# A change to a kernel

A Trainium2 kernel in raw Bass. Each change is traced through the code before it is run; then its result is given, and at the end why.

## The inputs

From the reference program:

~~~python
kernel_name = 'mk_perceiver_d1_seqx_r8_c4ef7a'
~~~

The reference program's inputs, by name, type and shape:

~~~text
x: float32 [32, 64, 128]
ctx_1024: float32 [32, 128, 128]
mask_SxS2_ik0: int32 [64, 128]
L0_xattn_Wq: float32 [128, 128]
L0_xattn_bq: float32 [128]
L0_xattn_Wk: float32 [128, 128]
L0_xattn_bk: float32 [128]
L0_xattn_Wv: float32 [128, 128]
L0_xattn_bv: float32 [128]
L0_xattn_Wo: float32 [128, 128]
L0_xattn_bo: float32 [128]
L0_attn_A: float32 [32]
L0_attn_Wb: float32 [128, 32]
L0_attn_bb: float32 [32]
L0_attn_Wc: float32 [32, 128]
L0_attn_bc: float32 [128]
L0_attn_Wd: float32 [128, 128]
L0_attn_bd: float32 [128]
L0_attn_Wdelta: float32 [128, 32]
L0_attn_bdelta: float32 [32]
L0_ffn_routers: float32 [4, 128, 16]
L0_ffn_W1: float32 [16, 128, 512]
L0_ffn_W2: float32 [16, 512, 128]
~~~

## The kernel

This version passes the check below. Parts that the changes do not touch are left out, as marked.

~~~python
from contextlib import ExitStack
import concourse.bass as bass
from concourse import mybir
P = 128
F32 = mybir.dt.float32
BF16 = mybir.dt.bfloat16
I32 = mybir.dt.int32
ACT = mybir.ActivationFunctionType
ALU = mybir.AluOpType
AX = mybir.AxisListType.X
EPS = 1e-5
MASKED = -1e30
HEADS = 16
def ds(start, size):
    return bass.ds(start, size)
def perceiver_block(nc, x, ctx, mask, Wq, bq, Wk, bk, Wv, bv, Wo, bo, A, Wb, bb, Wc, bc, Wd, bd,
                    Wdelta, bdelta, routers, W1, W2, out):
    B, S, D = x.shape
# ... lines 19 to 21 left out
    L, _, E = routers.shape
    FF = W1.shape[2]
    N = B * S
    NT = N // P
# ... lines 26 to 29 left out
    PIECES = NT + E - 1
    PC = 32
    FC = FF // P
    FIRST = 4
    ADDED = NT - 6
    PARTS = [(0, 4), (4, 7), (7, 10), (10, 13), (13, 16)]
    HALVES = [(0, 8), (8, 16)]
    assert D == P and T == P and S * 2 == P and NG == 4 and E == 16 and L % 2 == 0
# ... lines 38 to 43 stand in the diff
    out_rows = out.rearrange("b s d -> (b s) d")
    out_t = out_rows.rearrange("(t p) d -> p t d", p=P)
    def col(v):
        return v.rearrange("(n a) -> n a", a=1)
    with ExitStack() as stack:
        def sb(name, shape, dt=F32):
            return stack.enter_context(nc.sbuf_tensor(name, shape, dt))
        def sem(name):
            return stack.enter_context(nc.semaphore(name))
        banks = [stack.enter_context(nc.psum_tensor(f"bank{i}", [P, 512], F32)) for i in range(8)]
        wq, wk, wv, wo, wd = (sb(n, [P, D]) for n in ("wq", "wk", "wv", "wo", "wd"))
# ... lines 55 to 61 stand in the diff
        bdl4, bb4, a4 = sb("bdl4", [P, 1]), sb("bb4", [P, 1]), sb("a4", [P, 1])
        a_tmp = sb("a_tmp", [P, 4])
        ident = sb("ident", [P, P])
# ... lines 65 to 76 left out
        iota_j = sb("iota_j", [P, PC])
# ... lines 78 to 80 left out
        sorted_pos = sb("sorted_pos", [P, NT])
# ... lines 82 to 84 left out
        cur = sb("cur", [P, NT, D])
        curT = sb("curT", [P, N])
# ... lines 87 to 97 left out
        bvr2 = sb("bvr2", [P, BT * D])
        vm = sb("vm", [P, 3, BT * 4, 160])
        nmax = sb("nmax", [P, 4, 4])
        pp = sb("pp", [P, 4, 512])
        ppT = sb("ppT", [P, 4, 512])
# ... lines 103 to 106 left out
        ex, eq, nth, rk = (sb(n, [P, 256]) for n in ("ex", "eq", "nth", "rk"))
        ohb = sb("ohb", [P, 256], BF16)
        nmx, mx, sm, place, hop, counts, ends, shift = (
            sb(n, [P, 16]) for n in ("nmx", "mx", "sm", "place", "hop", "counts", "ends", "shift"))
# ... lines 111 to 118 stand in the diff
        vals = sb("vals", [P, NT, 2], BF16)
# ... lines 120 to 128 stand in the diff
        pcmp = sb("pcmp", [1, PC, E - 1])
        pexp, pexp_tile = sb("pexp", [1, PC]), sb("pexp_tile", [1, PC])
        piece_expert = sb("piece_expert", [1, PC], I32)
# ... lines 132 to 147 stand in the diff
        scored = [sem(f"scored{r}") for r in range(4)]
        x2_gathered = [sem(f"x2_gathered{t}") for t in range(NT)]
        gathered = [sem(f"gathered{t}") for t in range(NT)]
# ... lines 151 to 154 left out
        later_weights = [
            (wdl[:], Wdelta), (wb[:], Wb), (wd[:], Wd), (rt[:], routers.rearrange("l d e -> d l e")),
# ... lines 157 to 161 left out
        W_LATER = 16 * len(later_weights)
        assert len(later_weights) <= 3 * (NT - 4)
        def each_tile(body):
            for t in range(NT):
                body(t, t % 2, first=t == 0, last=t == NT - 1)
        def parts(r):
            return HALVES if r == 0 else PARTS
        def nth_part(r, b):
            return b + 1 + (0 if r == 0 else len(HALVES) + (r - 1) * len(PARTS))
        def nth_placed(r, b):
# ... lines 172 to 179 stand in the diff
            return [b for b, (a, z) in enumerate(PARTS) if z - 1 == tile]
        def piece_steps(step):
            for i in range(PIECES + 2):
# ... lines 183 to 187 left out
        def wait_alone(eng, which, value):
            eng.wait_ge(which, value)
            eng.sem_inc(s["waited_alone"], 1)
# ... lines 191 to 194 left out
        def _(sp):
            sp.dma_start(xs[:, 0:FIRST, :], x_t[:, 0:FIRST, :]).then_inc(s["x_first_loaded"], 16)
            def load_ctx(t, u, first, last):
                if t >= 2:
                    wait_alone(sp, s["tr_done"], t - 1)
                sp.dma_start(cx[:, u, :, :], ctx_t[:, ds(t * BT, BT), :]).then_inc(ctx_loaded[u], 16)
            def clear_region(e):
                sp.dma_start(region[e * N:(e + 1) * N, :].rearrange("(p k n) d -> p k (n d)", p=P, k=4),
                             zero_rows[:].unsqueeze(1).broadcast_to([P, 4, 4 * ROW])) \
                    .then_inc(s["region_cleared"], 16)
            load_ctx(0, 0, True, False)
            for dst, src in attention_weights:
                sp.dma_start(dst, src).then_inc(s["w_loaded"], 16)
            load_ctx(1, 1, True, False)
            sp.dma_start(xs[:, FIRST:NT, :], x_t[:, FIRST:NT, :]).then_inc(s["x_loaded"], 16)
            for t in range(2, NT):
# ... lines 211 to 217 stand in the diff
                for dst, src in later_weights[3 * (t - 4):3 * (t - 3)] if t >= 4 else []:
                    sp.dma_start(dst, src).then_inc(s["later_loaded"], 16)
            sp.wait_ge(s["zeros_ready"], 1)
            sp.wait_ge(s["x_updated"], NT)
            for e in range(E - 4):
                clear_region(e)
            sp.wait_ge(s["x2_ready"], 4)
            sp.dma_start(out_t, xs[:]).then_inc(s["x2_stored"], 16)
            sp.wait_ge(s["xT_mm"], NT)
            for e in range(E - 4, E):
                clear_region(e)
            sp.wait_ge(s["x2_stored"], 16)
        @block.gpsimd
        def _(pool):
            g = nc.gpsimd
            g.memset(ident[:], 0.0)
# ... lines 234 to 284 left out
            def tile_of(t):
# ... lines 286 to 291 left out
            def add_out_bias(t):
                pool.wait_ge(s["xln_ready"], t + 1)
                g.tensor_tensor(tile_of(t), tile_of(t), bor[:], ALU.add).then_inc(s["xo_ready"], 1)
# ... lines 295 to 310 left out
            queries(1, 1)
            pool.wait_ge(s["rstd_ready"], 2)
            xln_tile(3, 1)
# ... lines 314 to 325 stand in the diff
            pool.wait_ge(s["ids_ready"], 1)
            def scatter_rows(r):
                for b, (a, z) in enumerate(parts(r)):
                    pool.wait_ge(s["place_ready"], nth_placed(r, b))
                    for t in range(a, z):
                        g.indirect_dma_start(
                            out=region,
                            out_offset=bass.IndirectOffsetOnAxis(ap=place_i[:, t:t + 1], axis=0),
                            in_=yrows[(r + 1) % 2][:, t, :], in_offset=None).then_inc(s["scattered"], 16)
            def gather_rows(layer):
                for t in range(NT):
                    if t == 0 and layer == 0:
                        pool.wait_ge(s["source_ready"], 1)
                        pool.wait_ge(s["rows_stored"], 16)
                    elif t == 0:
                        pool.wait_ge(s["source_ready"], 2 * layer)
                        pool.wait_ge(s["scattered"], layer * 16 * NT)
                    elif t >= 4:
                        if t == 4 and layer > 0:
                            pool.wait_ge(s["source_ready"], 2 * layer + 1)
                        pool.wait_ge(s["xT_mm"], layer * NT + t - 3)
                    g.indirect_dma_start(
                        out=xin[:, t, :], out_offset=None, in_=token_rows if layer == 0 else region,
                        in_offset=bass.IndirectOffsetOnAxis(ap=source_i[:, t:t + 1], axis=0)) \
                        .then_inc(gathered[t], 16)
            def carry_ids(layer):
                for t in range(NT):
# ... lines 353 to 359 stand in the diff
                for t in range(NT):
                    pool.wait_ge(gathered[t], L * 16)
                g.tensor_copy(token_i[:], xin[:, :, ID]).then_inc(s["token_ready"], 1)
                pool.wait_ge(s["token_ready"], 1)
                pool.wait_ge(s["x2_stored"], 16)
                for t in range(ADDED, NT):
                    pool.wait_ge(s["y_ready"], (L - 1) * PIECES + t)
                    g.indirect_dma_start(
                        out=yrows[0][:, t, 0:D], out_offset=None, in_=out_rows,
                        in_offset=bass.IndirectOffsetOnAxis(ap=token_i[:, t:t + 1], axis=0)) \
                        .then_inc(x2_gathered[t], 16)
                for t in range(ADDED):
                    pool.wait_ge(s["out_row"], t + 1)
                    g.indirect_dma_start(
                        out=out_rows, out_offset=bass.IndirectOffsetOnAxis(ap=token_i[:, t:t + 1], axis=0),
                        in_=yrows[0][:, t, 0:D], in_offset=None, compute_op=ALU.add).then_inc(s["out_scattered"], 16)
                for t in range(ADDED, NT):
                    pool.wait_ge(s["out_row"], t + 1)
                    g.indirect_dma_start(
                        out=out_rows, out_offset=bass.IndirectOffsetOnAxis(ap=token_i[:, t:t + 1], axis=0),
                        in_=yrows[0][:, t, 0:D], in_offset=None).then_inc(s["out_scattered"], 16)
                pool.wait_ge(s["out_scattered"], 16 * NT)
            pool.wait_ge(s["oht_ready"], 1)
# ... lines 383 to 386 left out
            for layer in range(L):
                gather_rows(layer)
                if layer + 1 < L:
                    carry_ids(layer)
                    if layer == 0:
                        pool.wait_ge(s["region_cleared"], 16 * E)
# ... lines 393 to 396 left out
        def _(act):
# ... lines 398 to 414 left out
            def evac_qk(t, u):
                act.wait_ge(s["qk_done"], t + 1)
                if t >= 2:
                    act.wait_ge(s["qm_ready"], t - 1)
                    if t >= 4:
                        act.wait_ge(s["x_updated"], t - 3)
# ... lines 421 to 435 left out
            def evac_pt(t, r):
# ... lines 437 to 439 left out
                a.copy(ppT[:, r, :], banks[4][:, :]).then_inc(s["pt_evac_act"], 1)
            def tile(t, u, first, last):
                if not first:
                    evac_pt(t - 1, 2)
                if not last and not first:
                    evac_qk(t + 1, 1 - u)
                if not first:
                    evac_pt(t - 1, 3)
                for r in range(4):
                    exp_scores(t, r, first)
            evac_qk(0, 0)
            evac_qk(1, 1)
            std_of(2, slice(FIRST, NT))
# ... lines 453 to 458 stand in the diff
                    a.copy(curT[:, q * 512:(q + 1) * 512], banks[q][:, :]).then_inc(s["t_evac"], 1)
# ... lines 460 to 465 stand in the diff
            act.wait_ge(s["act_step"], step[0])
            a.activation(a_tmp[:, 1:2], a_tmp[:, 0:1], ACT.Exp, scale=-1.0)
            act.wait_ge(s["scan_mm"], 1)
            a.activation(sC[:], banks[4][:, :], ACT.Abs, bias=bdl4[:, 0:1]).then_inc(s["scan_abs"], 1)
            act.wait_ge(s["scan_abs"], 1)
            a.activation(sC[:], sC[:], ACT.Exp, scale=-1.0).then_inc(s["act_step"], 1)
            step[0] += 1
# ... lines 473 to 487 stand in the diff
                a0, z = parts(r)[b]
                act.wait_ge(s["rmax_ready"], nth_part(r, b))
                if r == 0:
# ... lines 491 to 511 stand in the diff
                def step(i):
                    if i < PIECES:
                        e = entry(piece_expert, i, mybir.EngineType.Activation, E - 1)
                        if i >= 2:
                            act.wait_ge(s["h_mm"], layer * PIECES + (i - 1))
                        a.copy(w1_piece[:, i % 2, :], w1[:, ds(e * FF, FF)]).then_inc(s["w1_staged"], 1)
                    if i < NT:
                        act.wait_ge(s["xT_mm"], layer * NT + (i + 1))
                        a.copy(xT[:, i * P:(i + 1) * P], banks[i % 2][:, 0:P]).then_inc(s["xT_evac"], 1)
                    if 0 <= i - 1 < PIECES:
                        j = i - 1
                        act.wait_ge(s["h_mm"], layer * PIECES + (j + 1))
                        if j >= 2:
# ... lines 525 to 539 stand in the diff
        @block.tensor
        def _(pe):
            mm = nc.tensor.matmul
            pe.wait_ge(s["consts_pool"], 3)
            def transposes_in(t, u):
# ... lines 545 to 548 left out
                elif t >= 2:
                    pe.wait_ge(s["v_evac"], t - 1)
                nc.tensor.transpose(banks[5][:, 0:P], xln[:, u, :], ident[:])
                nc.tensor.transpose(banks[5][:, P:2 * P], cx[:, u, 0, :], ident[:])
                nc.tensor.transpose(banks[5][:, 2 * P:3 * P], cx[:, u, 1, :], ident[:]) \
                    .then_inc(s["tr_done"], 1)
            def project_qk(t, u):
# ... lines 556 to 558 left out
                if t >= 5:
                    pe.wait_ge(s["x_updated"], t - 4)
# ... lines 561 to 628 left out
            def project_out(t, u):
                pe.wait_ge(s["attn_ready"], t + 1)
                if t >= 1:
                    pe.wait_ge(s["x_updated"], t)
# ... lines 633 to 668 left out
            def stay_warm(bank, products):
                for n in range(products):
                    mm(bank[:, :].rearrange("p (k t) -> p k t", k=4), onesb[:],
                       trib[:].unsqueeze(1).broadcast_to([P, 4, P]), start=True, stop=True)
            def transpose_tiles(tiles, wait_for_quarter):
                for q in range(4):
                    wait_for_quarter(q)
                    for k in range(4):
# ... lines 677 to 683 stand in the diff
            for w, bank in ((wdl, banks[4]), (wb, banks[5])):
                for g in range(NG):
                    last = mm(bank[H * g:H * (g + 1), :], w[:], curT[:, g * GW:(g + 1) * GW],
                              start=True, stop=True)
                last.then_inc(s["scan_mm"], 1)
# ... lines 689 to 698 stand in the diff
                last = mm(banks[k // 4][:, (k % 4) * P:(k % 4 + 1) * P], sC[:, c * P:(c + 1) * P],
# ... lines 700 to 706 stand in the diff
                    return banks[5][:, a * E:z * E]
                for k in range(NT):
                    if k % 8 == 0:
                        pe.wait_ge(s["oh_ready"], nth_part(0, k // 8))
                    hot = ohb[:, experts(k, k + 1)]
                    mm(blocks(k + 1, NT + 1).rearrange("p (k e) -> p k e", e=E), onesb[:],
                       hot.unsqueeze(1).broadcast_to([P, NT - k, E]), start=(k == 0), stop=False)
                    last = mm(blocks(k, k + 1), trib[:], hot, start=False, stop=(k == NT - 1))
                last.then_inc(s["rank_mm"], 1)
            def invert():
                pe.wait_ge(s["carried_ready"], 1)
                for k in range(NT):
                    if k % (NT // 2) == 0:
                        pe.wait_ge(s["inv_in"], k // (NT // 2) + 1)
                    last = mm(banks[4][:, 0:2 * NT], ohr[:, k, :],
                              carried[:, k, :, :].rearrange("p v j -> p (v j)"), start=(k == 0), stop=(k == NT - 1))
                last.then_inc(s["inv_done"], 1)
            def ranks(r, b):
                a, z = PARTS[b]
# ... lines 726 to 728 left out
                def count_in(first, hot, start=False, stop=False):
                    return mm(blocks(first, top).rearrange("p (k e) -> p k e", e=E), onesb[:],
                              hot.unsqueeze(1).broadcast_to([P, top - first, E]), start=start, stop=stop)
# ... lines 732 to 734 left out
                for k in range(a):
                    count_in(a, ohb[:, experts(k, k + 1)])
                pe.wait_ge(s["oh_ready"], nth_part(r, b))
                for k in range(a, z):
                    hot = ohb[:, experts(k, k + 1)]
                    if k + 1 < top:
# ... lines 741 to 780 stand in the diff
                        if layer == 0:
                            pe.wait_ge(gathered[i], 16)
                        else:
                            pe.wait_ge(s["scaled"], (layer - 1) * NT + i + 1)
                        if i >= 2:
                            pe.wait_ge(s["xT_evac"], layer * NT + (i - 1))
                        nc.tensor.transpose(banks[i % 2][:, 0:P], xin[:, i, 0:D], ident[:]) \
                            .then_inc(s["xT_mm"], 1)
# ... lines 789 to 794 stand in the diff
                            pe.wait_ge(s["xT_evac"], layer * NT + (j + 1))
                        pe.wait_ge(s["w1_staged"], count(j + 1))
                        if j >= 2:
                            pe.wait_ge(s["h_ready"], count(j - 1))
                        for c in range(FC):
                            last = mm(banks[2 + j % 2][:, c * P:(c + 1) * P],
                                      w1_piece[:, j % 2, c * P:(c + 1) * P], xT[:, ds(tile_of[j] * P, P)],
                                      start=True, stop=True)
                            if c == 1 and i < PIECES:
                                tile_of.append(entry(piece_tile, i, mybir.EngineType.PE, NT - 1))
# ... lines 805 to 832 stand in the diff
                one_layer(layer)
        @block.vector
        def _(dve):
            v = nc.vector
            step = [0]
            def link(ins):
                ins.then_inc(s["dve_step"], 1)
                step[0] += 1
                dve.wait_ge(s["dve_step"], step[0])
            def tile_stats(t):
                return v.bn_stats(st[:, ds(t, 1), :].rearrange("p a k -> p (a k)"),
                                  xs[:, ds(t, 1), :].rearrange("p a d -> p (a d)")).then_inc(s["x_stats"], 1)
            def finish_stats(n, done, tiles):
                dve.wait_ge(s["x_stats"], done)
                m, gap, r = mean[:, tiles], half_gap[:, tiles], rstd[:, tiles]
                v.tensor_tensor(m, st[:, tiles, 1], st[:, tiles, 4], ALU.add)
# ... lines 849 to 853 left out
                v.scalar_tensor_tensor(r, gap, 0.25, r, ALU.mult, ALU.add).then_inc(s["stats_ready"], 1)
# ... lines 855 to 873 left out
            def make_masks():
                dve.wait_ge(s["consts_pool"], 3)
                v.tensor_reduce(out=own_head[:], in_=head_of[:].rearrange("p (g j) -> p j g", j=4), axis=AX,
                                op=ALU.add).then_inc(s["consts_dve"], 1)
# ... lines 878 to 882 left out
                v.tensor_reduce(out=keep_any[:], in_=keep[:], axis=AX, op=ALU.max).then_inc(s["consts_dve"], 1)
# ... lines 884 to 891 left out
            def scores_max(t, r, first):
# ... lines 893 to 895 left out
                v.tensor_reduce(out=nmax[:, r, :], in_=banks[r][:, :].rearrange("p (k t) -> p k t", k=4),
                                axis=AX, op=ALU.max, negate=True).then_inc(s["nmax_ready"], 1)
# ... lines 898 to 903 left out
            def evac_pt(t, r):
# ... lines 905 to 907 left out
                v.tensor_copy(ppT[:, r, :], banks[4 + r][:, :]).then_inc(s["pt_evac_dve"], 1)
# ... lines 909 to 915 left out
            def residual(t, u):
# ... lines 917 to 919 left out
                v.scalar_tensor_tensor(xt, banks[7][:, 3 * P:4 * P], keep_any[:, 0:1], xt, ALU.mult, ALU.add) \
                    .then_inc(s["x_updated"], 1)
                dve.wait_ge(s["x_updated"], t + 1)
# ... lines 923 to 954 left out
            dve.wait_ge(s["later_loaded"], W_LATER)
# ... lines 956 to 960 left out
            for q in (0, 2):
                dve.wait_ge(s["t_done"], q + 1)
                v.tensor_copy(curT[:, q * 512:(q + 1) * 512], banks[q][:, :]).then_inc(s["t_evac"], 1)
# ... lines 964 to 979 left out
            link(v.tensor_tensor_scan(sC[:], not_first[:], sB[:], 0.0, ALU.mult, ALU.add))
# ... lines 981 to 988 left out
            normalise_even_quarters(yrows[1])
            def by_expert(ap):
                return ap.rearrange("p (k e) -> p k e", e=E)
            def over_e(ap, n):
                return ap.unsqueeze(2).broadcast_to([P, n, E])
            def over_k(ap, n):
# ... lines 995 to 1002 stand in the diff
                else:
                    last = v.tensor_tensor(by_expert(ex[:, experts(a, z)]), logits, over_e(nmx[:, a:z], z - a), ALU.add)
                last.then_inc(s["rmax_ready"], 1)
            def choose(r, b):
                a, z = parts(r)[b]
                n, cols = z - a, experts(a, z)
                dve.wait_ge(s["ex_ready"], nth_part(r, b))
                link(v.tensor_reduce(out=mx[:, a:z], in_=by_expert(ex[:, cols]), axis=AX, op=ALU.max))
                link(v.tensor_tensor(by_expert(eq[:, cols]), by_expert(ex[:, cols]), over_e(mx[:, a:z], n),
                                     ALU.is_equal))
                link(v.tensor_tensor_scan(nth[:, cols], not_first16[:, cols], eq[:, cols], 0.0, ALU.mult, ALU.add))
                v.scalar_tensor_tensor(ohb[:, cols], nth[:, cols], 1.0, eq[:, cols], ALU.is_equal, ALU.mult) \
                    .then_inc(s["oh_ready"], 1)
            def weigh(r, b):
                a, z = parts(r)[b]
                link(v.tensor_reduce(out=sm[:, a:z], in_=by_expert(ex[:, experts(a, z)]), axis=AX, op=ALU.add))
# ... lines 1019 to 1021 left out
            def weigh_at_once():
                link(v.tensor_reduce(out=sm[:], in_=by_expert(ex[:]), axis=AX, op=ALU.add))
                link(v.reciprocal(sm[:], sm[:]))
                dve.wait_ge(s["ids_ready"], 1)
                v.scalar_tensor_tensor(yrows[1][:, :, GATE], mx[:], 0.5, sm[:], ALU.mult, ALU.mult) \
                    .then_inc(s["gates_ready"], 1)
            def put(r, b):
                a, z = PARTS[b]
                dve.wait_ge(s["rank_done"], nth_placed(r, b))
                link(v.tensor_tensor(rk[:, experts(a, z)], rank_bank(b)[:, experts(a, z)], ohb[:, experts(a, z)],
                                     ALU.mult))
                link(v.tensor_reduce(out=place[:, a:z], in_=by_expert(rk[:, experts(a, z)]), axis=AX, op=ALU.add))
                v.tensor_copy(place_i[:, a:z], place[:, a:z]).then_inc(s["place_ready"], 1)
            def sources(a, z):
# ... lines 1036 to 1040 left out
                v.tensor_tensor(source_i[:, a:z], hop[:, a:z], sorted_pos[:, a:z], ALU.add) \
                    .then_inc(s["source_ready"], 1)
# ... lines 1043 to 1046 left out
            def find_tokens():
                dve.wait_ge(s["rank_mm"], 1)
                link(v.tensor_tensor_scan(ends[:], ones[:, 0:E], banks[5][:, NT * E:(NT + 1) * E], 0.0,
                                          ALU.mult, ALU.add))
                link(v.tensor_tensor(starts[:], ends[:], banks[5][:, NT * E:(NT + 1) * E], ALU.subtract))
                link(v.tensor_tensor(by_expert(rk[:]), by_expert(banks[5][:, 0:NT * E]), over_k(starts[:], NT),
                                     ALU.add))
                link(v.tensor_tensor(rk[:], rk[:], ohb[:], ALU.mult))
                link(v.tensor_reduce(out=place[:], in_=by_expert(rk[:]), axis=AX, op=ALU.add))
# ... lines 1056 to 1058 left out
                v.tensor_tensor(oht[:], iota_r[:, 0:NT].unsqueeze(1).broadcast_to([P, NT, NT]),
                                tile_i[:].unsqueeze(2).broadcast_to([P, NT, NT]), ALU.is_equal) \
                    .then_inc(s["oht_ready"], 1)
                for half in range(2):
                    a = slice(half * NT // 2, (half + 1) * NT // 2)
# ... lines 1064 to 1070 stand in the diff
                v.tensor_tensor(source_i[:], inv[:, 1, :], token[:], ALU.add).then_inc(s["source_ready"], 1)
            def begin_layer(layer):
                if layer == 0:
                    find_tokens()
                else:
                    link(v.tensor_tensor(counts[:], banks[2][:, NT * E:(NT + 1) * E], region_at[:], ALU.subtract))
                    v.tensor_scalar(shift[:], counts[:], -1.0, float(N), ALU.mult, ALU.add)
                    link(v.tensor_tensor_scan(ends[:], ones[:, 0:E], counts[:], 0.0, ALU.mult, ALU.add))
                    sources(0, 4)
                link(v.tensor_copy(end_i[:], ends[0:1, :]))
                link(v.tensor_scalar(end_i[:], end_i[:], P.bit_length() - 1, None, ALU.logical_shift_right))
                link(v.tensor_tensor(first_piece[:], end_i[:], iota_e1[:], ALU.add))
                link(v.tensor_tensor(pcmp[:], iota_j[0:1, :].unsqueeze(2).broadcast_to([1, PC, E - 1]),
                                     first_piece[:, 0:E - 1].unsqueeze(1).broadcast_to([1, PC, E - 1]),
                                     ALU.is_ge))
                link(v.tensor_reduce(out=pexp[:], in_=pcmp[:], axis=AX, op=ALU.add))
                v.tensor_copy(piece_expert[:], pexp[:])
                link(v.tensor_tensor(pexp_tile[:], iota_j[0:1, :], pexp[:], ALU.subtract))
                v.tensor_scalar(piece_tile[:], pexp_tile[:], float(NT - 1), None, ALU.min) \
# ... lines 1090 to 1100 stand in the diff
                    scale(layer, 1)
            def one_layer(layer):
                routes = layer + 1 < L
                r = layer + 1
                begin_layer(layer)
                def count(j):
                    return layer * PIECES + j
                def finish(t):
                    dve.wait_ge(s["y_ready"], count(t + E))
                    if t >= ADDED:
                        dve.wait_ge(x2_gathered[t], 16)
                        v.scalar_tensor_tensor(yrows[0][:, t, 0:D], yrows[layer % 2][:, t, 0:D],
                                               xin[:, t, GATE:GATE + 1], yrows[0][:, t, 0:D], ALU.mult, ALU.add) \
                            .then_inc(s["out_row"], 1)
                    else:
                        v.tensor_scalar(yrows[0][:, t, 0:D], yrows[layer % 2][:, t, 0:D], xin[:, t, GATE:GATE + 1],
                                        None, ALU.mult).then_inc(s["out_row"], 1)
                def step(i):
                    if layer > 0 and i + 2 < NT:
                        scale(layer, i + 2)
                    if 0 <= i - 1 < PIECES:
                        j = i - 1
                        dve.wait_ge(s["tanh_done"], count(j + 1))
                        if j >= 2:
                            dve.wait_ge(s["y_mm"], count(j - 1))
                        v.scalar_tensor_tensor(hh[:, j % 2, :], th[:, j % 2, :], 1.0, banks[2 + j % 2][:, :],
                                               ALU.add, ALU.mult).then_inc(s["h_ready"], 1)
                    if 0 <= i - 2 < PIECES:
                        j = i - 2
                        tile_of = entry(piece_tile, j, mybir.EngineType.DVE, NT - 1)
# ... lines 1131 to 1153 stand in the diff
            for q in (1, 3):
                dve.wait_ge(s["t_done"], 4 + q + 1)
                v.tensor_copy(curT[:, q * 512:(q + 1) * 512], banks[q][:, :]).then_inc(rowsT_evac[q], 1)
            largest(0, 0)
            largest(0, 1)
# ... lines 1159 to 1161 left out
            for layer in range(L):
# ... lines 1163 to 1183 left out
~~~

## The check

Each version is built for the chip and then run in the instruction-level simulator with its race detector on. The run must end, and the outputs must be finite and agree with the reference within bounds. A version can fail by a data race, a semaphore race, a deadlock, NaN or inf, wrong values, a read of memory that it has not written, or a refusal by the build. The simulator fills memory that was never written with NaN and refuses most reads of bytes that still belong to an earlier tile.

## Change 1, to the kernel above

~~~diff
--- before.py
+++ after.py
@@ -38,6 +38,8 @@
     x_t = x.rearrange("b s d -> (b s) d").rearrange("(t p) d -> p t d", p=P)
     ctx_t = ctx.rearrange("b t d -> t b d")
     ROW = 132
+    LG = E
+    WW = LG + D
     OLD, GATE, ID = D, D + 1, D + 2
     region = nc.dram_tensor("expert_rows", (E * N, ROW), F32, kind="Internal").ap()
     token_rows = nc.dram_tensor("token_rows", (N, ROW), F32, kind="Internal").ap()
@@ -55,7 +57,8 @@
         wdl, wb = sb("wdl", [D, H]), sb("wb", [D, H])
         wc_own = sb("wc_own", [P, NG, D])
         w1 = sb("w1", [P, E * FF])
-        w2 = sb("w2", [P, E * FF])
+        w2 = sb("w2", [P, E * FC * WW])
+        w2_blocks = w2[:].rearrange("p (n w) -> p n w", w=WW)
         rt = sb("rt", [P, L, E])
         bqc, bkc = sb("bqc", [P, 1]), sb("bkc", [P, 1])
         bvr, bor, bcr, bdr = (sb(n, [P, D]) for n in ("bvr", "bor", "bcr", "bdr"))
@@ -111,8 +114,8 @@
         place_i, source_i, token_i = (sb(n, [P, NT], I32) for n in ("place_i", "source_i", "token_i"))
         expert_at, piece_at = (sb(n, [P, NT]) for n in ("expert_at", "piece_at"))
         xin = sb("xin", [P, NT, ROW])
-        yrows = [sb(f"yrows{i}", [P, NT, ROW]) for i in range(2)]
-        yT = sb("yT", [P, 2, P])
+        sums = [sb(f"sums{i}", [P, NT, LG + ROW]) for i in range(2)]
+        yrows = [rows[:, :, LG:LG + ROW] for rows in sums]
         zero_rows = sb("zero_rows", [P, 4 * ROW])
         starts, token = sb("starts", [P, E]), sb("token", [P, NT])
         row_i, tile_i = sb("row_i", [P, NT], I32), sb("tile_i", [P, NT], I32)
@@ -120,9 +123,6 @@
         oht = sb("oht", [P, NT, NT], BF16)
         carried = sb("carried", [P, NT, 2, NT], BF16)
         ohr = sb("ohr", [P, NT, P], BF16)
-        ends_cmp = sb("ends_cmp", [P, NT, E])
-        jump = sb("jump", [P, NT, E])
-        piece_hot = sb("piece_hot", [P, PC, NT])
         wpiece = sb("wpiece", [P, PC])
         end_i = sb("end_i", [1, E], I32)
         first_piece = sb("first_piece", [1, E])
@@ -132,16 +132,22 @@
         piece_tile = sb("piece_tile", [1, PC], I32)
         xT = vm[:].rearrange("p u n x -> p (u n x)")[:, 0:N]
         th, hh, w1_piece = pp[:, 0:2, :], pp[:, 2:4, :], ppT[:, 0:2, :]
+        w2_routed = cur[:].rearrange("p t d -> p (t d)").rearrange("p (n l e) -> p n l e", l=L - 2, e=E)
+        ends_cmp = curT[:, 0:NT * E].rearrange("p (k e) -> p k e", e=E)
+        jump = curT[:, NT * E:2 * NT * E].rearrange("p (k e) -> p k e", e=E)
+        piece_hot = curT[:, 2 * NT * E:4 * NT * E].rearrange("p (j k) -> p j k", k=NT)
+        w2T = [pp[:, u, :] if u < 4 else ppT[:, u - 2, :] for u in (0, 1, 2, 3, 4, 5, 0, 1, 2, 3, 4, 5, 0, 1, 4, 5)]
+        flip_bank = [banks[b] for b in (6, 7, 6, 7, 5, 6, 0, 1, 2, 3, 7, 0, 5, 6, 7, 4)]
         names = """x_first_loaded x_loaded w_loaded later_loaded w1_loaded w2_loaded stored rows_stored
             consts_pool consts_late consts_dve consts_mm dve_step act_step
             stats_ready sqrt_ready offset_ready ln_even ln_odd
             xln_ready tr_done a_evac qk_done v_done qk_evac v_evac qm_ready exp_done
             pt_done pt_evac_dve pt_evac_act od_done attn_ready wo_done x_updated x_stats xb_ready
             t_done t_evac scan_mm scan_abs scan_soft scan_cum scan_b scan_exp scan_h scan_out x2_ready
-            yrow_consts region_cleared y_zeroed ids_ready yT_mm yT_evac logits_done rmax_ready ex_ready oh_ready rank_done
+            yrow_consts region_cleared y_zeroed ids_ready logits_done rmax_ready ex_ready oh_ready rank_done
             place_ready source_ready pieces_ready scaled scattered x2_stored zeros_ready gates_ready rank_mm oht_ready inv_in carried_ready inv_done token_ready out_row out_scattered
             nmax_ready xo_ready rden_ready rstd_ready
-            waited_alone xT_mm xT_evac w1_staged h_mm tanh_done h_ready y_mm y_ready
+            waited_alone w2T_mm w2T_evac slot_mm slot_evac slot_ready xT_mm xT_evac w1_staged h_mm tanh_done h_ready y_mm y_ready
             """.split()
         s = dict(zip(names, [sem(n) for n in names]))
         ctx_loaded = [sem(f"ctx_loaded{u}") for u in range(2)]
@@ -172,8 +178,7 @@
             return b + 1 + (r - 1) * len(PARTS)
         def rank_bank(b):
             return banks[2] if b == len(PARTS) - 1 else banks[5]
-        def logits_bank(r, b):
-            return banks[(4, 6)[b % 2] if r == 0 else (1, 4)[b % 2]]
+        logits_bank = banks[4], banks[7]
         def experts(a, z):
             return slice(a * E, z * E)
         def ending(tile):
@@ -211,7 +216,7 @@
                 load_ctx(t, t % 2, False, False)
                 for e in ([2 * t - 4, 2 * t - 3] if t < 4 else [t]):
                     sp.dma_start(w1[:, e * FF:(e + 1) * FF], W1[e]).then_inc(s["w1_loaded"], 16)
-                    sp.dma_start(w2[:, e * FF:(e + 1) * FF].rearrange("p (c d) -> p c d", c=FC),
+                    sp.dma_start(w2_blocks[:, e * FC:(e + 1) * FC, LG:WW],
                                  W2[e].rearrange("(c p) d -> p c d", p=P)).then_inc(s["w2_loaded"], 16)
                 if t == 4:
                     sp.wait_ge(s["consts_late"], 2)
@@ -314,12 +319,13 @@
             add_out_bias(3)
             pool.wait_ge(s["consts_late"], 2)
             g.memset(zero_rows[:], 0.0).then_inc(s["zeros_ready"], 1)
-            g.memset(yrows[0][:], 0.0).then_inc(s["y_zeroed"], 1)
+            g.memset(sums[0][:], 0.0).then_inc(s["y_zeroed"], 1)
             each_tile(pool_tile)
             wait_normalised(pool, 0, 2)
             wait_normalised(pool, 0, 3)
             g.tensor_tensor(xs[:], xs[:], bcr[:].unsqueeze(1).broadcast_to([P, NT, D]), ALU.add) \
                 .then_inc(s["xb_ready"], 1)
+            g.memset(sums[1][:, :, 0:LG], 0.0)
             g.memset(yrows[1][:, :, D:ROW], 1.0).then_inc(s["yrow_consts"], 1)
             pool.wait_ge(s["yrow_consts"], 1)
             g.tensor_copy(yrows[1][:, :, ID], sorted_pos[:]).then_inc(s["ids_ready"], 1)
@@ -353,7 +359,7 @@
                     pool.wait_ge(gathered[t], (layer + 1) * 16)
                 g.tensor_copy(yrows[layer % 2][:, :, OLD:ID + 1:2], xin[:, :, GATE:ID + 1]) \
                     .then_inc(s["ids_ready"], 1)
-                g.memset(yrows[(layer + 1) % 2][:], 0.0).then_inc(s["y_zeroed"], 1)
+                g.memset(sums[(layer + 1) % 2][:], 0.0).then_inc(s["y_zeroed"], 1)
                 pool.wait_ge(s["ids_ready"], layer + 2)
                 pool.wait_ge(s["y_zeroed"], layer + 2)
             def finish_rows():
@@ -453,6 +459,18 @@
             each_tile(tile)
             evac_pt(NT - 1, 2)
             evac_pt(NT - 1, 3)
+            def evac_flip(e):
+                act.wait_ge(s["w2T_mm"], e + 1)
+                if e >= 6:
+                    act.wait_ge(s["slot_mm"], e - 5 if e < 14 else e - 3)
+                a.copy(w2T[e], flip_bank[e][:, :]).then_inc(s["w2T_evac"], 1)
+            def evac_fold(e):
+                act.wait_ge(s["slot_mm"], e + 1)
+                folded = flip_bank[e][:, 0:FC * (L - 1) * E].rearrange("p (c r e) -> p c r e", c=FC, e=E)
+                a.copy(w2_blocks[:, e * FC:(e + 1) * FC, 0:LG], folded[:, :, 0, :])
+                a.copy(w2_routed[:, e * FC:(e + 1) * FC, :, :], folded[:, :, 1:L - 1, :]).then_inc(s["slot_evac"], 1)
+            evac_flip(0)
+            evac_flip(1)
             def evac_tiles():
                 for q in (1, 3):
                     act.wait_ge(s["t_done"], q + 1)
@@ -460,6 +478,8 @@
             std_of(3, slice(0, NT))
             normalise_odd_quarters(0, cur)
             evac_tiles()
+            evac_fold(0)
+            evac_fold(1)
             act.wait_ge(s["later_loaded"], W_LATER)
             a.activation(a_tmp[:, 0:1], a4[:], ACT.Abs).then_inc(s["act_step"], 1)
             step[0] += 1
@@ -473,15 +493,20 @@
             act.wait_ge(s["act_step"], step[0])
             a.activation(sC[:], sC[:], ACT.Ln, bias=1.0)
             a.activation(a_tmp[:, 2:3], a_tmp[:, 1:2], ACT.Ln, bias=1.0).then_inc(s["scan_soft"], 1)
+            evac_flip(2)
+            evac_flip(3)
             act.wait_ge(s["scan_cum"], 1)
             a.activation(decay[:, :, 1:S + 1], sD[:].rearrange("p (b t) -> p b t", t=S), ACT.Exp,
                          scale=-1.0).then_inc(s["scan_exp"], 1)
             act.wait_ge(s["scan_b"], 1)
             a.activation(sA[:], sD[:], ACT.Exp).then_inc(s["scan_exp"], 1)
+            evac_fold(2)
             for q in range(4):
                 act.wait_ge(s["scan_out"], q + 1)
                 a.copy(xs[:, 4 * q:4 * q + 4, :].rearrange("p t d -> p (t d)"), banks[q][:, :]) \
                     .then_inc(s["x2_ready"], 1)
+            evac_flip(4)
+            evac_fold(3)
             std_of(4, slice(0, NT))
             normalise_odd_quarters(1, yrows[1])
             def exponentials(r, b):
@@ -491,21 +516,27 @@
                     last = a.activation(ex[:, experts(a0, z)], ex[:, experts(a0, z)], ACT.Exp)
                 else:
                     for t in range(a0, z):
-                        last = a.activation(ex[:, experts(t, t + 1)], logits_bank(r, b)[:, experts(t, t + 1)],
+                        last = a.activation(ex[:, experts(t, t + 1)], sums[(r + 1) % 2][:, t, 0:LG],
                                             ACT.Exp, bias=nmx[:, t:t + 1], scale=xin[:, t, GATE:GATE + 1])
                 last.then_inc(s["ex_ready"], 1)
             for q in (0, 2):
                 act.wait_ge(s["t_done"], 4 + q + 1)
                 a.copy(curT[:, q * 512:(q + 1) * 512], banks[q][:, :]).then_inc(rowsT_evac[q], 1)
+            evac_fold(4)
+            evac_flip(5)
             for b in range(2):
                 exponentials(0, b)
+            for e in range(6, 10):
+                evac_flip(e)
             act.wait_ge(s["gates_ready"], 1)
-            a.dma_start(token_rows.rearrange("(t p) d -> p t d", p=P), yrows[1][:]).then_inc(s["rows_stored"], 16)
-            def evac_yT(layer, t):
-                act.wait_ge(s["yT_mm"], layer * NT + t + 1)
-                if t >= 2:
-                    act.wait_ge(s["logits_done"], (layer + 1) * NT + t - 1)
-                a.copy(yT[:, t % 2, :], banks[0][:, 0:P]).then_inc(s["yT_evac"], 1)
+            a.dma_start(token_rows.rearrange("(t p) d -> p t d", p=P), yrows[1]).then_inc(s["rows_stored"], 16)
+            evac_fold(5)
+            evac_flip(10)
+            evac_fold(6)
+            evac_fold(7)
+            for e in range(11, E):
+                evac_flip(e)
+                evac_fold(e - 3)
             def one_layer(layer):
                 routes = layer + 1 < L
                 act.wait_ge(s["pieces_ready"], layer + 1)
@@ -525,15 +556,16 @@
                             act.wait_ge(s["h_ready"], layer * PIECES + (j - 1))
                         a.activation(th[:, j % 2, :], banks[2 + j % 2][:, :], ACT.Tanh, scale=0.5) \
                             .then_inc(s["tanh_done"], 1)
-                    if routes and 0 <= i - 18 < NT - 1:
-                        evac_yT(layer, i - 18)
+                    if layer == 0 and i < 3:
+                        evac_fold(E - 3 + i)
                     if routes:
-                        for b in ending(i - 19):
+                        for b in ending(i - 18):
                             exponentials(layer + 1, b)
                 piece_steps(step)
                 if routes:
-                    evac_yT(layer, NT - 1)
                     exponentials(layer + 1, 4)
+                if layer + 2 < L:
+                    a.copy(w2_blocks[:, :, 0:LG], w2_routed[:, :, layer, :]).then_inc(s["slot_ready"], 1)
             act.wait_ge(s["w1_loaded"], 16 * E)
             for layer in range(L):
                 one_layer(layer)
@@ -677,7 +709,27 @@
                         last = nc.tensor.transpose(banks[q][:, k * P:(k + 1) * P], tiles[:, 4 * q + k, 0:D],
                                                    ident[:])
                     last.then_inc(s["t_done"], 1)
-            stay_warm(banks[5], 14)
+            def flip(e):
+                for c in range(FC):
+                    last = nc.tensor.transpose(flip_bank[e][:, c * P:(c + 1) * P],
+                                               w2_blocks[:, e * FC + c, LG:WW], ident[:])
+                last.then_inc(s["w2T_mm"], 1)
+            def fold(e):
+                pe.wait_ge(s["w2T_evac"], e + 1)
+                routers_of_sums = rt[:, 1:L, :].rearrange("p l e -> p (l e)")
+                cols = (L - 1) * E
+                for c in range(FC):
+                    last = mm(flip_bank[e][:, c * cols:(c + 1) * cols], w2T[e][:, c * P:(c + 1) * P],
+                              routers_of_sums, start=True, stop=True)
+                last.then_inc(s["slot_mm"], 1)
+            pe.wait_ge(s["w2_loaded"], 16 * E)
+            pe.wait_ge(s["later_loaded"], W_LATER)
+            flip(0)
+            pe.wait_ge(s["x_updated"], NT)
+            flip(1)
+            fold(0)
+            fold(1)
+            stay_warm(banks[5], 4)
             transpose_tiles(cur, lambda q: wait_normalised(pe, 0, q))
             pe.wait_ge(s["t_evac"], 4)
             pe.wait_ge(s["later_loaded"], W_LATER)
@@ -689,10 +741,13 @@
             for k in range(NT):
                 mm(banks[k // 4][:, (k % 4) * P:(k % 4 + 1) * P], curT[:, k * P:(k + 1) * P], wd[:],
                    start=(k % 4 == 0), stop=False)
+            pe.wait_ge(s["slot_evac"], 2)
+            flip(2)
+            flip(3)
             pe.wait_ge(s["xb_ready"], 1)
             for k in range(NT):
                 mm(banks[k // 4][:, (k % 4) * P:(k % 4 + 1) * P], ident[:], xs[:, k, :], start=False, stop=False)
-            stay_warm(banks[7], 8)
+            fold(2)
             pe.wait_ge(s["scan_h"], 1)
             for k in range(NT):
                 g, c = k // GT, k % GT
@@ -700,7 +755,12 @@
                           wc_own[:, g, :], start=False, stop=(k % 4 == 3))
                 if k % 4 == 3:
                     last.then_inc(s["scan_out"], 1)
-            stay_warm(banks[7], 24)
+            flip(4)
+            fold(3)
+            pe.wait_ge(s["slot_evac"], 3)
+            flip(5)
+            fold(4)
+            stay_warm(banks[4], 8)
             pe.wait_ge(s["x2_ready"], 4)
             def ranks_at_once():
                 def blocks(a, z):
@@ -741,40 +801,45 @@
                         count_in(k + 1, hot)
                     last = mm(blocks(k, k + 1), trib[:], hot, start=False, stop=(k == z - 1))
                 last.then_inc(s["rank_done"], 1)
-            def logits(r, t, b, rowsT):
-                mm(logits_bank(r, b)[:, experts(t, t + 1)], rowsT, rt[:, r, :], start=True, stop=True) \
-                    .then_inc(s["logits_done"], 1)
+            def logits(t, b):
+                mm(logits_bank[b][:, experts(t, t + 1)], curT[:, t * P:(t + 1) * P], rt[:, 0, :],
+                   start=True, stop=True).then_inc(s["logits_done"], 1)
+            pe.wait_ge(s["slot_evac"], 4)
             transpose_tiles(yrows[1], lambda q: wait_normalised(pe, 1, q))
             for q in range(4):
                 pe.wait_ge(rowsT_evac[q], 1)
                 for t in range(4 * q, 4 * q + 4):
-                    logits(0, t, q // 2, curT[:, t * P:(t + 1) * P])
-            stay_warm(banks[7], 4)
+                    logits(t, q // 2)
+            for e in range(6, 10):
+                flip(e)
+            pe.wait_ge(s["slot_evac"], 5)
             ranks_at_once()
-            stay_warm(banks[7], 16)
+            fold(5)
+            flip(10)
+            fold(6)
+            fold(7)
+            pe.wait_ge(s["slot_evac"], 7)
+            flip(11)
+            fold(8)
+            pe.wait_ge(s["oht_ready"], 1)
+            flip(12)
+            fold(9)
+            flip(13)
+            fold(10)
             invert()
-            stay_warm(banks[7], 12)
-            pe.wait_ge(s["w2_loaded"], 16 * E)
+            pe.wait_ge(s["slot_evac"], 11)
+            flip(14)
+            fold(11)
+            pe.wait_ge(s["source_ready"], 1)
+            flip(15)
+            fold(12)
+            pe.wait_ge(s["slot_evac"], 12)
             def one_layer(layer):
                 routes = layer + 1 < L
                 r = layer + 1
                 pe.wait_ge(s["pieces_ready"], layer + 1)
                 def count(j):
                     return layer * PIECES + j
-                def part_of(t):
-                    return [b for b, (a, z) in enumerate(PARTS) if a <= t < z][0]
-                def transpose_y(t):
-                    pe.wait_ge(s["y_ready"], count(t + E))
-                    if t >= 1:
-                        pe.wait_ge(s["yT_evac"], layer * NT + t)
-                    nc.tensor.transpose(banks[0][:, 0:P], yrows[layer % 2][:, t, 0:D], ident[:]) \
-                        .then_inc(s["yT_mm"], 1)
-                def logits_y(t):
-                    b = part_of(t)
-                    pe.wait_ge(s["yT_evac"], layer * NT + t + 1)
-                    if b >= 2 and t == PARTS[b][0]:
-                        pe.wait_ge(s["ex_ready"], nth_part(r, b - 2))
-                    logits(r, t, b, yT[:, t % 2, :])
                 tile_of = [entry(piece_tile, 0, mybir.EngineType.PE, NT - 1)]
                 def transpose_x(i):
                     if i < NT:
@@ -789,6 +854,8 @@
                 def step(i):
                     if i != 1:
                         transpose_x(i)
+                    if layer == 0 and i == 0:
+                        fold(E - 3)
                     if 0 <= i - 1 < PIECES:
                         j = i - 1
                         if j < NT:
@@ -805,28 +872,28 @@
                         last.then_inc(s["h_mm"], 1)
                     if i == 1:
                         transpose_x(i)
-                    if routes and 0 <= i - 18 < NT - 1:
-                        transpose_y(i - 18)
+                    if layer == 0 and i in (1, 2):
+                        fold(E - 3 + i)
                     if 0 <= i - 2 < PIECES:
                         j = i - 2
                         e = entry(piece_expert, j, mybir.EngineType.PE, E - 1)
                         pe.wait_ge(s["h_ready"], count(j + 1))
                         if j >= 2:
                             pe.wait_ge(s["y_ready"], count(j - 1))
+                        elif layer == 0 and j == 0:
+                            pe.wait_ge(s["slot_evac"], E)
+                        elif routes and j == 0:
+                            pe.wait_ge(s["slot_ready"], layer)
+                        first = 0 if routes else LG
                         for c in range(FC):
-                            last = mm(banks[6 + j % 2][:, 0:D], hh[:, j % 2, c * P:(c + 1) * P],
-                                      w2[:, ds(e * FF + c * P, P)], start=(c == 0), stop=(c == FC - 1))
+                            last = mm(banks[6 + j % 2][:, first:WW], hh[:, j % 2, c * P:(c + 1) * P],
+                                      w2[:, ds((e * FC + c) * WW + first, WW - first)], start=(c == 0), stop=(c == FC - 1))
                         last.then_inc(s["y_mm"], 1)
-                    if routes and 0 <= i - 18 < NT - 1:
-                        logits_y(i - 18)
                     if routes:
-                        for b in ending(i - 20):
+                        for b in ending(i - 19):
                             ranks(r, b)
                 piece_steps(step)
                 if routes:
-                    transpose_y(NT - 1)
-                    stay_warm(banks[7], 2)
-                    logits_y(NT - 1)
                     ranks(r, 4)
                     stay_warm(banks[7], 34)
             for layer in range(L):
@@ -995,8 +1062,12 @@
                 return ap.unsqueeze(1).broadcast_to([P, n, E])
             def largest(r, b):
                 a, z = parts(r)[b]
-                dve.wait_ge(s["logits_done"], r * NT + z)
-                logits = by_expert(logits_bank(r, b)[:, experts(a, z)])
+                if r == 0:
+                    dve.wait_ge(s["logits_done"], z)
+                    logits = by_expert(logits_bank[b][:, experts(a, z)])
+                else:
+                    dve.wait_ge(s["y_ready"], (r - 1) * PIECES + z - 1 + E)
+                    logits = sums[(r + 1) % 2][:, a:z, 0:LG]
                 link(v.tensor_reduce(out=nmx[:, a:z], in_=logits, axis=AX, op=ALU.max, negate=True))
                 if r > 0:
                     last = v.tensor_tensor(nmx[:, a:z], nmx[:, a:z], xin[:, a:z, GATE], ALU.mult)
@@ -1064,7 +1135,7 @@
                     v.tensor_tensor(ohr[:, a, :], iota_r[:].unsqueeze(1).broadcast_to([P, NT // 2, P]),
                                     row_i[:, a].unsqueeze(2).broadcast_to([P, NT // 2, P]), ALU.is_equal) \
                         .then_inc(s["inv_in"], 1)
-                link(v.tensor_tensor(ends_cmp[:], over_e(sorted_pos[:], NT), over_k(ends[:], NT), ALU.is_ge))
+                link(v.tensor_tensor(ends_cmp, over_e(sorted_pos[:], NT), over_k(ends[:], NT), ALU.is_ge))
                 dve.wait_ge(s["inv_done"], 1)
                 inv = banks[4][:, 0:2 * NT].rearrange("p (v j) -> p v j", v=2)
                 link(v.tensor_copy(token[:], inv[:, 0, :]))
@@ -1090,11 +1161,11 @@
                     .then_inc(s["pieces_ready"], 1)
                 if layer > 0:
                     sources(4, NT)
-                link(v.tensor_reduce(out=expert_at[:], in_=ends_cmp[:], axis=AX, op=ALU.add))
+                link(v.tensor_reduce(out=expert_at[:], in_=ends_cmp, axis=AX, op=ALU.add))
                 link(v.tensor_tensor(piece_at[:], expert_at[:], iota_r[:, 0:NT], ALU.add))
-                link(v.tensor_tensor(piece_hot[:], iota_j[:].unsqueeze(2).broadcast_to([P, PC, NT]),
+                link(v.tensor_tensor(piece_hot, iota_j[:].unsqueeze(2).broadcast_to([P, PC, NT]),
                                      piece_at[:].unsqueeze(1).broadcast_to([P, PC, NT]), ALU.is_equal))
-                link(v.tensor_reduce(out=wpiece[:], in_=piece_hot[:], axis=AX, op=ALU.add))
+                link(v.tensor_reduce(out=wpiece[:], in_=piece_hot, axis=AX, op=ALU.add))
                 dve.wait_ge(s["y_zeroed"], layer + 1)
                 if layer > 0:
                     scale(layer, 0)
@@ -1131,23 +1202,22 @@
                         dve.wait_ge(s["y_mm"], count(j + 1))
                         if j >= 1:
                             dve.wait_ge(s["y_ready"], count(j))
-                        sorted_tile = yrows[layer % 2][:, ds(tile_of, 1), 0:D].rearrange("p a d -> p (a d)")
-                        v.scalar_tensor_tensor(sorted_tile, banks[6 + j % 2][:, 0:D], wpiece[:, j:j + 1],
+                        first = 0 if routes else LG
+                        sorted_tile = sums[layer % 2][:, ds(tile_of, 1), first:WW].rearrange("p a d -> p (a d)")
+                        v.scalar_tensor_tensor(sorted_tile, banks[6 + j % 2][:, first:WW], wpiece[:, j:j + 1],
                                                sorted_tile, ALU.mult, ALU.add).then_inc(s["y_ready"], 1)
                     if routes:
+                        for b in ending(i - 17):
+                            largest(r, b)
                         for b in ending(i - 18):
-                            largest(r, b)
-                        for b in ending(i - 19):
                             choose(r, b)
                             weigh(r, b)
-                        for b in ending(i - 21):
+                        for b in ending(i - 20):
                             put(r, b)
                     elif 0 <= i - 17 < NT:
                         finish(i - 17)
                 piece_steps(step)
                 if routes:
-                    put(r, 3)
-                    largest(r, 4)
                     choose(r, 4)
                     weigh(r, 4)
                     put(r, 4)
~~~

### Trace

1. Hunks in diff order.
   - Constants: LG = 16 and WW = 144. `w2` becomes E*FC blocks of 144 columns, with `w2_blocks` as its view.
   - `sums` (148 wide) replaces the `yrows` tensors, and `yrows` becomes a view. `yT` goes.
   - `ends_cmp`, `jump`, `piece_hot` move into `curT`; `w2_routed` into `cur`; `w2T` into `pp`/`ppT`. `flip_bank` names PSUM banks.
   - Semaphores: `yT_mm` and `yT_evac` go; `w2T_mm`, `w2T_evac`, `slot_mm`, `slot_evac`, `slot_ready` come. `logits_bank` becomes banks 4 and 7.
   - SP loads W2 into columns 16:144. Pool clears `sums`.
   - ACT gains `evac_flip`, `evac_fold` and a slot copy; `exponentials` reads `sums`.
   - PE gains `flip` and `fold`, loses `transpose_y`/`logits_y`, and issues y products 144 wide (128 in the last layer).
   - DVE: `largest` reads `sums`; steps move to 17, 18, 20.

2. Shapes. `banks[2 + j % 2][:, :]` is 512 wide for th, so FC = 4. `cur` has 2048 columns and `w2_routed` needs 64 blocks of (L-2)*16, so L = 4 fits exactly. One fold is 4*48 = 192 columns, inside one bank. `curT` holds 256 + 256 + 512 = 1024 of its columns. SBUF growth is 4096 (w2) + 2048 (sums) - 1024 (yT) - 1024 - 1024 - 2048 = 1024 bytes per partition. The total cannot be formed from the printed lines.

3. Arithmetic. `flip` gives [d, f]; `fold` gives `w2T.T @ rt` = [f, 48], laid out as c, r, e. `folded[:, :, 0, :]` is router 1, used at layer 0 where r = 1. `w2_routed[..., layer, :]` for layers 0 and 1 is routers 2 and 3, for layers 1 and 2. Layer 3 uses first = 16 and reads no slot. The same `wpiece` mask accumulates y and its logits, so the slot equals y·router, and `scale=xin[..GATE]` still applies. Matches.

4. Does a flip overwrite an undrained bank? Banks are 6,7,6,7,5,6,0,1,2,3,7,0,5,6,7,4.
   - flip(0), bank 6, comes before `x_updated`. Bank 6's attention use is left out; the last printed attention product, `project_out`, is in bank 7. flip(1), bank 7, follows `x_updated` NT, the residual's read.
   - flips 2 and 3 follow `slot_evac` 2. flip(4), bank 5, follows the scan outputs, whose operand came through `scan_h`. flip(5) follows `slot_evac` 3, so fold(2) has left bank 6.
   - Transposes and logits follow `slot_evac` 4, so bank 7 is drained. flips 6-9 follow all four `rowsT_evac`.
   - `ranks_at_once` follows `slot_evac` 5, draining bank 5. flip(10), bank 7, follows its `oh_ready` waits, which follow `largest(0,1)`.
   - flip(11), bank 0, follows `slot_evac` 7. flip(12), bank 5, follows `oht_ready`, issued after the three linked DVE reads of bank 5. flip(13), bank 6, needs fold(5) evacuated; value 7 covers it. flip(14), bank 7, follows `slot_evac` 11. flip(15), bank 4, follows `source_ready`, after `inv` is read.
   Each fold waits `w2T_evac` e+1 before rewriting its flip's bank. Only flip(0) rests on unseen lines.

5. `w2T` buffers. Slots repeat with distance 6 for e = 6..13, and the wait `e - 5` is exact: e = 12 reuses e = 6 and needs `slot_mm` 7. e = 14 reuses e = 10's slot and waits 11; e = 15 reuses e = 11's and waits 12. Layer 0 then writes `th` = pp 0:2, where w2T[12] and w2T[13] live. fold(12) precedes the layer and fold(13) sits in step 0, both before the first `h_mm`. The Trainium skill (TensorE) states that matmuls complete in program order, so tanh, waiting `h_mm`, is behind both reads. w2T[14] and [15] are ppT 2 and 3, while `w1_piece` uses ppT 0 and 1. Closed.

6. Can the queues deadlock? ACT order is flip 0, 1; fold 0, 1; flip 2, 3; fold 2; flip 4; fold 3; fold 4; flip 5; flips 6-9; fold 5; flip 10; folds 6, 7; then pairs (11, 8) to (15, 12).
   - PE `slot_evac` 7 needs evac_fold(6), behind evac_flip(10); PE has already issued flip(10), fold(6), fold(7).
   - PE `slot_evac` 11 needs pair (13, 10); flip(13) and fold(10) are issued.
   - `slot_evac` 12 needs (14, 11); both are issued. ACT's (15, 12) needs flip(15), which follows `source_ready`, and fold(12), also issued.
   - Layer 0: folds 13, 14, 15 fall in PE steps 0, 1, 2. ACT step 1 needs `xT_mm` 2, which PE issues before fold(14). Step 2 issues fold(15) before waiting `slot_evac` 16. evac_fold(15) needs `h_mm` 2 first, already issued in that step.
   No cycle.

7. Overlaid memory. `w2_routed` in `cur`: evac_fold(0) stands after `evac_tiles`, which waits `t_done` 4, so PE has read all of `cur`. `ends_cmp` and `piece_hot` in `curT`: DVE writes follow `rank_mm`, which PE issues after the layer-0 logits, the last curT reads. Later `jump` writes are DVE's own. Closed in the printed lines.

8. The slot copy reads ACT's own earlier `w2_routed` with no direct wait. Is it ordered? evac_fold increments `slot_evac`; PE waits 16 before y; DVE waits `y_mm`; ACT waits `rmax_ready` for part 4, which follows `y_ready` 31. The same chain orders the copy after PE's last read of the old slot. PE layers 1 and 2 wait `slot_ready` 1 and 2. evac_fold's first copy has no increment; the Trainium skill (PSUM) calls ScalarE's queue strict FIFO, and the existing Ln pair before `scan_soft` relies on its second increment likewise. That closes it as far as the printed usage shows.

9. Is each part finished when `largest` reads? It waits `y_ready` at (r-1)*31 + z + 15. A piece j ≥ z+15 has tile ≥ j-15 ≥ z, so tiles below z are final. DVE runs part z at step z+16, whose y is j = z+14, count z+15. The last, z = 16, is step 32, the final index of PIECES+2 = 33 trips. `choose` and ACT use z+17, PE ranks z+18, `put` z+19. Part 3 (z = 13) puts at step 32, so dropping `put(r, 3)` is right; part 4's remaining stages are explicit. PE's ranks need only DVE's previous step: no cycle.

10. Clearing `sums`. Pool's memset at layer 1 rewrites `sums[0]`, which ACT and DVE read in layer 0. It follows all gathers, which follow `scattered`, `place_ready`, `oh_ready`, `ex_ready`. `OLD:ID+1:2` lands at columns 144 and 146 of `sums`, outside the 144 that DVE accumulates.

11. Operands. Folds are fp32 in SBUF to PSUM at start partition 0. Moving width is 144, and `ds((e*FC+c)*144+first, ...)` ends at 9216 for e = 15, c = 3: in bounds. GpSimd touches no PSUM here. Semaphores grow by three.

12. Weighing: no fault found. The riskiest new access is DVE and ACT reading slots of `sums` while dynamic accumulation goes on, closed by `dve.wait_ge(s["y_ready"], (r - 1) * PIECES + z - 1 + E)`. Residual risks are the unseen attention use of bank 6 and the 1 KiB of space. Forecast: it passes.

Verdict before the run: it passes the check (chance of passing: 82 in 100).

### Result

The version passed the check. It also gave the right result on a Trainium2 chip.

## Why change 1 passed

A near version failed with a data race:

~~~text
PsumBankConflict: PSUM bank conflict (core 0): PE WRITE(bank0) and the earlier Activation READ(bank0) both use PSUM bank 0, partitions 0-31, and nothing orders them: the earlier instruction is Activation instruction #402 and engine PE is only synchronized with Activation instructions through #393.
Prior Instruction I-1737 : ACT TensorCopy out=[dt.float32@cur_set+1536:[[2048, 128], [1, 128]]] in=[dt.float32@bank0_set+16:[[512, 128], [48, 4], [1, 32]]]  update:S[slot_evac]++1
[cut]
~~~

From that version to this one (the hunks that bear on the fault; 2 others are left out):

~~~diff
--- before.py
+++ after.py
@@ -137,6 +137,6 @@
         jump = curT[:, NT * E:2 * NT * E].rearrange("p (k e) -> p k e", e=E)
         piece_hot = curT[:, 2 * NT * E:4 * NT * E].rearrange("p (j k) -> p j k", k=NT)
-        w2T = [pp[:, 0, :], pp[:, 1, :], pp[:, 2, :], pp[:, 3, :], ppT[:, 2, :], ppT[:, 3, :]]
-        flip_bank = [banks[b] for b in (6, 7, 6, 7, 5, 6, 0, 1, 2, 3, 7, 6, 0, 1, 2, 3)]
+        w2T = [pp[:, u, :] if u < 4 else ppT[:, u - 2, :] for u in (0, 1, 2, 3, 4, 5, 0, 1, 2, 3, 4, 5, 0, 1, 4, 5)]
+        flip_bank = [banks[b] for b in (6, 7, 6, 7, 5, 6, 0, 1, 2, 3, 7, 0, 5, 6, 7, 4)]
         names = """x_first_loaded x_loaded w_loaded later_loaded w1_loaded w2_loaded stored rows_stored
             consts_pool consts_late consts_dve consts_mm dve_step act_step
@@ -819,13 +819,20 @@
             fold(6)
             fold(7)
-            for e in range(11, 14):
-                pe.wait_ge(s["slot_evac"], e - 5)
-                flip(e)
-                fold(e - 3)
+            pe.wait_ge(s["slot_evac"], 7)
+            flip(11)
+            fold(8)
+            pe.wait_ge(s["oht_ready"], 1)
+            flip(12)
+            fold(9)
+            flip(13)
+            fold(10)
             invert()
-            for e in range(14, E):
-                pe.wait_ge(s["slot_evac"], e - 5)
-                flip(e)
-                fold(e - 3)
+            pe.wait_ge(s["slot_evac"], 11)
+            flip(14)
+            fold(11)
+            pe.wait_ge(s["source_ready"], 1)
+            flip(15)
+            fold(12)
+            pe.wait_ge(s["slot_evac"], 12)
             def one_layer(layer):
                 routes = layer + 1 < L
~~~

The tightest place is the entry to layer 0, where `nc.tensor.transpose(banks[i % 2][:, 0:P], ...)` takes banks 0 and 1 and the h products take `banks[2 + j % 2]`, while folds may still wait for ACT to drain them. What keeps it right is `pe.wait_ge(s["slot_evac"], 12)` together with `flip_bank` ending in 0, 5, 6, 7, 4. Folds 0 to 11 cover every use of banks 0 to 3 (e = 6, 7, 8, 9, 11), and folds 12 to 15 sit in banks 5, 6, 7 and 4.

The near version put e = 12 to 15 in banks 0, 1, 2, 3, and its last wait on `slot_evac` before the layer was `e - 5` at e = 15, that is 10. The message's ACT read writes `cur_set+1536`. Each expert takes 4*32 = 128 columns there, so 1536 is e = 12: the second copy of `evac_fold(12)`, out of bank 0. The PE write is likely `transpose_x(0)`; the printed part of the message does not name it.

The deciding rule is in the message: two engines on one PSUM bank and the same partitions need an order. The Trainium skill (PSUM) states the same per bank and quadrant, with a hardware error on a collision. The near version on a chip: not run.

The trace in hindsight. The forecast was right. The bank walk in step 4 carried it, but beyond the flips and folds it tested only the transposes, logits and ranks before layer 0. It did not ask whether layer 0's x transposes and h products meet undrained folds; step 6 used `slot_evac` 12 only against deadlock, and step 12 named another access as riskiest.

Step 4 is false in "Only flip(0) rests on unseen lines": flip(4) takes bank 5, which `scan_mm` filled from `wb`, and its reader stands in left-out lines, so at least two flips do.

Recounted and sound: growth of 1024 bytes, waits 7, 11 and 12 for `w2T`, 31 for the last `largest`, steps z+16 to z+19. The result settles bank 6 at flip(0), bank 5 at flip(4) and the space. Step 8 leaned partly on existing usage.

To carry over. When work is interleaved through shared PSUM banks, list for each bank its last reader before the next phase starts, and check that a wait before the phase's first use of that bank counts that reader.
